# A change to a kernel

A Trainium2 kernel in raw Bass. Each change is traced through the code before it is run; then its result is given, and at the end why.

## The inputs

From the reference program:

~~~python
kernel_name = 'mk_gnn_preln_d4_gnn_r8_20fe96'
~~~

The reference program's inputs, by name, type and shape:

~~~text
x: float32 [6250, 128]
src: int32 [106250]
dst: int32 [106250]
L0_gnn_mlp_w1: float32 [256, 64]
L0_gnn_mlp_b1: float32 [64]
L0_gnn_mlp_w2: float32 [64, 1]
L0_gnn_mlp_b2: float32 [1]
L0_gnn_conv_w: float32 [128, 128]
L0_gnn_conv_b: float32 [128]
L1_gnn_W1: float32 [128, 256]
L1_gnn_b1: float32 [256]
L1_gnn_W2: float32 [256, 128]
L1_gnn_b2: float32 [128]
L2_gnn_Wm1: float32 [128, 256]
L2_gnn_bm1: float32 [256]
L2_gnn_Wm2: float32 [256, 128]
L2_gnn_bm2: float32 [128]
L2_gnn_Wn1: float32 [256, 256]
L2_gnn_bn1: float32 [256]
L2_gnn_Wn2: float32 [256, 128]
L2_gnn_bn2: float32 [128]
L3_gnn_W0: float32 [128, 128]
L3_gnn_b0: float32 [128]
L3_gnn_W1: float32 [128, 128]
L3_gnn_b1: float32 [128]
L3_gnn_W2: float32 [128, 128]
L3_gnn_b2: float32 [128]
~~~

## The kernel

This version passes the check below. Parts that the changes do not touch are left out, as marked.

~~~python
import concourse.bass as bass
from concourse import mybir
from contextlib import ExitStack
P = 128
N = 6250
E = 106250
D = 128
MH = 64
HID = 256
EPS = 1e-5
WIN_SHIFT = 7
NW = -(-N // P)
CB = 5
NC = -(-NW // CB)
NB = NC * CB
CN = CB * P
T = -(-E // P)
TC = -(-T // P)
TPAD = TC * P
STEPS = T + NW - 1
S = 4
RING = 6
# ... lines 23 to 25 left out
KEYS = 4
NORMS = 4
GROUPS = -(-STEPS // S)
# ... lines 29 to 34 stand in the diff
EARLIER = len(SETS) - 1
# ... lines 36 to 38 left out
RUN = 1024
RUN_TILES = RUN // P
RUNS = -(-E // RUN)
SLOTS = RUNS - 1
RA = RUNS // S
COLS = RUNS * RUN_TILES
# ... lines 45 to 56 left out
def after(eng, sem, value):
    if value > 0:
        eng.wait_ge(sem, value)
def pipeline(count, stages):
    for at in range(count + max(lag for lag, _ in stages)):
        for lag, stage in stages:
            if 0 <= at - lag < count:
                stage(at - lag)
class Own:
    def __init__(self, eng, sem):
        self.eng, self.sem, self.n = eng, sem, 0
    def done(self, instruction):
        instruction.then_inc(self.sem, 1)
        self.n += 1
    def wait(self):
        self.eng.wait_ge(self.sem, self.n)
def build(nc, a, out):
    f32, i32, bf16, f16 = mybir.dt.float32, mybir.dt.int32, mybir.dt.bfloat16, mybir.dt.float16
    ALU, ACT, AX = mybir.AluOpType, mybir.ActivationFunctionType, mybir.AxisListType
    ENG = mybir.EngineType
    table = nc.dram_tensor("table", (NB * P, MH + D), f32, kind="Internal").ap()
    h_rows = nc.dram_tensor("h_rows", (GROUPS, P, S * D), f32, kind="Internal").ap()
    low_list = nc.dram_tensor("low_list", (KPAD, P), bf16, kind="Internal").ap()
    edge_list = [nc.dram_tensor(n, (TPAD, P), i32, kind="Internal").ap() for n in ("src_list", "dst_list")]
    key_list = nc.dram_tensor("key_list", (KPAD, P), f32, kind="Internal").ap()
    adj = nc.dram_tensor("adj", (BLOCKS * P << ROW_BITS, 1), f16, kind="Internal").ap()
    adj_rows = adj.rearrange("(w p r) o -> w p (r o)", p=P, r=1 << ROW_BITS)
    with ExitStack() as ctx, ExitStack() as early:
        def sb(name, shape, dt=f32, at=ctx):
            return at.enter_context(nc.sbuf_tensor(name, shape, dt))
        def sem(name):
            return ctx.enter_context(nc.semaphore(name))
        x = sb("x", [P, NB, D])
        acc = sb("acc", [P, NB, D])
# ... lines 91 to 97 left out
        ident = sb("ident", [P, P])
# ... lines 99 to 102 left out
        room = spare_sum[:, :, :].rearrange("p c j -> p (c j)").bitcast(f32)
# ... lines 104 to 111 stand in the diff
        w_up2 = sb("w_L2_gnn_Wn1", [P, 2, HID])
        w_down = {n: sb("w_" + n, [P, 2, D]) for n in ("L1_gnn_W2", "L2_gnn_Wm2", "L2_gnn_Wn2")}
        b_row = {n: sb("b_" + n, [P, D]) for n in ("L0_gnn_conv_b", "L1_gnn_b2", "L2_gnn_bm2", "L2_gnn_bn2",
                                                   "L3_gnn_b0", "L3_gnn_b1", "L3_gnn_b2")}
        b_col = {n: sb("b_" + n, [P, 2]) for n in ("L1_gnn_b1", "L2_gnn_bm1", "L2_gnn_bn1")}
        b_mlp1 = sb("b_mlp1", [P, MH])
        w_mlp2 = sb("w_mlp2", [P, MH])
        b_mlp2 = sb("b_mlp2", [P, 1])
        half_b2 = sb("half_b2", [P, 1])
        src_of = sb("src_of", [P, KPAD], i32, early)
        local_dst = sb("local_dst", [P, KPAD], f32, early)
        window_of = sb("window_of", [P, KPAD], i32, early)
        weight = sb("weight", [P, KPAD], f32, early)
        tile_of = sb("tile_of", [P, TC], i32, early)
        h = sb("h", [P, NB, D], f32, early)
        dst_mlp = sb("dst_mlp", [P, NB, PARTS, MH], bf16, early)
        key = sb("key", [P, KPAD], f32, early)
        key_row = sb("key_row", [P, KEYS, S, P], f32, early)
        chunk_of = sb("chunk_of", [P, KPAD], f32, early)
# ... lines 131 to 145 left out
        ones = sb("ones", [P, P], f32, early)
# ... lines 147 to 153 left out
        rest = sb("rest", [P, 2, S], f32, early)
        weight_parts = sb("weight_parts", [P, 2, S, PARTS + 1], bf16, early)
        logit = sb("logit", [P, 2, S], f32, early)
        tanh_half = sb("tanh_half", [P, 2, S], f32, early)
# ... lines 158 to 176 stand in the diff
            onehot = sb("onehot", [P, SUMS, S, P], f32, turned)
# ... lines 178 to 201 left out
        stats_d = sb("stats_d", [P, nc.vector.BN_STATS_DIM])
# ... lines 203 to 212 stand in the diff
        ps_onehot_t = ps[:, 0:2 * BANK].bitcast(bf16).rearrange("p (r n) -> p r n", r=2)[:, :, 0:S * P].rearrange(
            "p r (s e) -> p r s e", s=S)
        ps_mlp = ps[:, 4 * BANK:6 * BANK].rearrange("p (r s m) -> p r s m", r=2, m=MH)
# ... lines 216 to 232 stand in the diff
        ps_down = ps[:, 5 * BANK:5 * BANK + D]
        def signals(name):
            return dict(
                fed=sem(name + "_fed"),
                turned=sem(name + "_turned"),
                turned_sb=sem(name + "_turned_sb"),
                multiplied=sem(name + "_multiplied"),
                taken=sem(name + "_taken"),
                written=sem(name + "_written"),
                stored=sem(name + "_stored"),
                variances=sem(name + "_variances"),
                roots=sem(name + "_roots"),
# ... lines 245 to 251 stand in the diff
        UPDATE = dict(kind="update", up=w_up2, up_b=b_col["L2_gnn_bn1"], down=w_down["L2_gnn_Wn2"])
# ... lines 253 to 255 left out
        LAYER = [GCN1, MESSAGE, UPDATE, GCN3A, GCN3B, GCN3C]
# ... lines 257 to 259 left out
        iotas = sem("iotas")
        prep = sem("prep")
        reached_set = sem("reached_set")
        tiles_counted = sem("tiles_counted")
        tile_of_set = sem("tile_of_set")
        steps_in = sem("steps_in")
        rows_f_set = sem("rows_f_set")
# ... lines 267 to 274 stand in the diff
        passed = sem("passed")
        inverses = sem("inverses")
        degree_roots = sem("degree_roots")
        in_sets_set = sem("in_sets_set")
        combined = sem("combined")
        spared = sem("spared")
        needed_counted = sem("needed_counted")
        needed_set = sem("needed_set")
        rows_n_set = sem("rows_n_set")
# ... lines 284 to 335 left out
        d_root = sem("d_root")
# ... lines 337 to 344 stand in the diff
            return range(SCATTERS * g // GROUPS, SCATTERS * (g + 1) // GROUPS)
# ... lines 346 to 366 left out
        def _(sp):
# ... lines 368 to 374 stand in the diff
            sp.wait_ge(pads_set, 2)
            for e, name in enumerate(("src", "dst")):
                sp.dma_start(rows_i[0:rest_rows, e, TC - 1, :],
# ... lines 378 to 397 stand in the diff
            sp.wait_ge(zero_set, 1)
            for g in range(GROUPS):
                rows_gathered(sp, g)
                sp.dma_start(h_rows[g].rearrange("p (s d) -> p s d", s=S), rows_0[:, g % RING, :, MH:MH + D]).then_inc(rows_kept[g % RING], 16)
# ... lines 402 to 439 left out
            for b in range(DB - 5, DB):
# ... lines 441 to 447 stand in the diff
        @block.gpsimd
        def _(pool):
            nc.gpsimd.iota(step_iota[:, :], [[1, KPAD]], base=0, channel_multiplier=0,
                           allow_small_or_imprecise_dtypes=True).then_inc(iotas, 1)
            nc.gpsimd.iota(tile_iota[:, :], [[P, TC]], base=0, channel_multiplier=1,
                           allow_small_or_imprecise_dtypes=True).then_inc(iotas, 1)
# ... lines 454 to 469 left out
            nc.gpsimd.affine_select(out=shift[:, :], in_=shift[:, :], compare_op=ALU.not_equal, fill=-1.0, base=1,
                                    pattern=[[-1, P]], channel_multiplier=1).then_inc(iotas, 1)
            nc.gpsimd.iota(dump[:, :], [[1, S]], base=DUMP * P, channel_multiplier=1 << ROW_BITS).then_inc(iotas, 1)
            nc.gpsimd.iota(dump_f[:, :], [[1, S]], base=DUMP * P, channel_multiplier=1 << ROW_BITS,
                           allow_small_or_imprecise_dtypes=True).then_inc(iotas, 1)
            nc.gpsimd.iota(spare_row[:, :, :], [[1, SLOTS], [0, RUN_TILES]], base=SPARE * P, channel_multiplier=0,
# ... lines 476 to 487 stand in the diff
                after(pool, rows_kept[g % RING], 16 * (g // RING))
                for s in range(S):
                    k = g * S + s
                    nc.gpsimd.indirect_dma_start(out=rows_0[:, g % RING, s, :], out_offset=None, in_=table[:, :],
                                                 in_offset=bass.IndirectOffsetOnAxis(ap=src_of[:, k:k + 1], axis=0)).then_inc(gathered[g % RING], 16)
            def scatter(g):
                pool.wait_ge(deduped, g + 1)
                for s in range(S):
                    k = g * S + s
# ... lines 497 to 503 stand in the diff
            for g in range(SCATTERS):
# ... lines 505 to 535 stand in the diff
                nc.scalar.copy(onehot_t[:, g % 2], ps_onehot_t[:, g % 2]).then_inc(e_turned_sb, 1)
# ... lines 537 to 540 left out
            def tanh_group(g):
                act.wait_ge(e_logit, g + 1)
                after(act, e_weight, g - 1)
# ... lines 544 to 550 stand in the diff
            nc.scalar.activation(dinv[:, :, :], dinv[:, :, :], ACT.Sqrt).then_inc(degree_roots, 1)
# ... lines 552 to 601 left out
                    take_root()
# ... lines 603 to 622 stand in the diff
            last.then_inc(nat_turned, 1)
# ... lines 624 to 645 stand in the diff
                    after(pe, p["turned_sb"], i)
                    for b in range(CB):
                        last = nc.tensor.transpose(ps_t[:, b * P:(b + 1) * P], chunk[:, b, :], ident[:, :])
                    last.then_inc(p["turned"], 1)
                def multiply(i):
                    after(pe, p["turned_sb"], i + 1)
                    after(pe, p["taken"], i)
                    for b in range(CB):
                        last = nc.tensor.matmul(ps_out[:, b, :], chunk_t[:, b * P:(b + 1) * P], p["conv"][:, :],
                                                start=True, stop=True)
                    last.then_inc(p["multiplied"], 1)
                pipeline(NC, [(0, turn), (1, multiply)])
# ... lines 658 to 690 left out
            def sum_rows(g):
                pe.wait_ge(onehots, GROUPS + g + 1)
                after(pe, added, (g - SUMS + 1) * S)
                pe.wait_ge(rows_back[g % RING], 16 * (g // RING + 1))
                for s in range(S):
                    last = nc.tensor.matmul(products[:, g % SUMS, s, :], onehot[:, g % SUMS, s, :], rows[:, g % RING, s, :],
# ... lines 697 to 705 stand in the diff
            pipeline(GROUPS, [(4, sum_degrees), (1, dst_half), (0, turn_onehots)])
# ... lines 707 to 769 left out
                    last = nc.tensor.matmul(ps_down, source_t[:, 0, :], one["conv"][:, :], start=True, stop=True)
# ... lines 771 to 797 left out
        def _(dve):
            made = [0]
            def link(instruction):
                made[0] += 1
                instruction.then_inc(prep, 1)
                dve.wait_ge(prep, made[0])
# ... lines 804 to 818 stand in the diff
                last = nc.vector.tensor_scalar(reached[:, c, :], step_iota[:, :], last_step[:, c:c + 1], None, ALU.is_gt)
            last.then_inc(reached_set, 1)
            for n in range(EARLIER):
# ... lines 822 to 837 stand in the diff
            dve.wait_ge(nat_changes, 1)
            nc.vector.tensor_scalar(changed[:, :].rearrange("p (h k) -> p h k", h=2), ps_changes, 0.0, None,
                                    ALU.not_equal).then_inc(changed_set, 1)
            of_runs = dst_nat[:, RUN_TILES:COLS].rearrange("p (n t) -> p n t", t=RUN_TILES)
# ... lines 842 to 851 stand in the diff
            nc.vector.tensor_copy(src_i[:, :], src_nat[:, :])
# ... lines 853 to 867 left out
            for k in range(2):
                at = COLS - 1 - (1 - k) * S
# ... lines 870 to 872 left out
            link(nc.vector.scalar_tensor_tensor(src_nat[:, :].rearrange("p (h k) -> p h k", h=2), ps_runs, float(1 << ROW_BITS),
                                                src_nat[:, :].rearrange("p (h k) -> p h k", h=2), ALU.mult, ALU.add))
# ... lines 875 to 893 stand in the diff
                return dinv[:, n, bass.ds(i * CB, CB)].unsqueeze(2).to_broadcast([P, CB, D])
            def row(b, m=D):
                return b[:, :].unsqueeze(1).to_broadcast([P, CB, m])
            def normalize(p, i, own, into):
                dve.sem_inc(passed, 1)
                for b in range(CB):
                    last = nc.vector.bn_stats(stats[:, b, :], x[:, bass.ds(i * CB + b, 1), :].rearrange("p o d -> p (o d)"))
                own.done(last)
                own.wait()
                dve.sem_inc(passed, 1)
                for b in range(CB):
                    last = nc.vector.bn_aggr(moments[:, b, :], stats[:, b, :])
                own.done(last)
                own.wait()
                nc.vector.tensor_scalar(rstd[:, :], moments[:, :, 1], EPS, None, ALU.add).then_inc(p["variances"], 1)
                after(dve, p["roots"], i + 1)
                own.done(nc.vector.reciprocal(rstd[:, :], rstd[:, :]))
                own.wait()
                for b in range(CB):
                    last = nc.vector.tensor_scalar(into[:, b, :], x[:, bass.ds(i * CB + b, 1), :].rearrange("p o d -> p (o d)"),
                                                   moments[:, b, 0:1], rstd[:, b:b + 1], ALU.subtract, ALU.mult)
                own.done(last)
                own.wait()
            def chunks(p, pre_item, post_item):
                own_pre, own_post = Own(dve, p["own_pre"]), Own(dve, p["own_post"])
                def pre_stage(i):
                    pre_item(i, own_pre)
                def post_stage(i):
                    after(dve, p["multiplied"], i + 1)
                    post_item(i, own_post)
                pipeline(NC, [(0, pre_stage), (1, post_stage)])
# ... lines 925 to 949 stand in the diff
# ... lines 950 to 983 left out
            def write_weights(g):
# ... lines 985 to 992 left out
                nc.vector.tensor_tensor(left, now, split[:, :, 0], ALU.subtract).then_inc(splitting, 1)
                dve.wait_ge(splitting, g * 4 + 3)
# ... lines 995 to 1001 stand in the diff
            for part in range(1, PARTS):
                nc.vector.tensor_tensor(deg[:, :, 0], deg[:, :, 0], deg[:, :, part], ALU.add).then_inc(inverses, 1)
                dve.wait_ge(inverses, part)
            both = deg[:, :, 0:PARTS + 1:PARTS].rearrange("p b c -> p c b")
            nc.vector.tensor_scalar(deg_ok[:, :, :], both, 1.0, 0.0, ALU.add, ALU.is_gt)
            nc.vector.tensor_scalar(dinv[:, :, :], both, 1.0, 1e-30, ALU.add, ALU.max).then_inc(inverses, 1)
# ... lines 1008 to 1055 left out
                nc.vector.tensor_tensor(chunk[:, :, :], some(acc, i), inverse(0, i), ALU.mult).then_inc(CONV0["fed"], 1)
# ... lines 1057 to 1071 left out
                nc.vector.tensor_tensor(to[2], table_f[:, :, :], to[1], ALU.subtract).then_inc(CONV0["written"], 1)
# ... lines 1073 to 1186 left out
~~~

## The check

Each version is built for the chip and then run in the instruction-level simulator with its race detector on. The run must end, and the outputs must be finite and agree with the reference within bounds. A version can fail by a data race, a semaphore race, a deadlock, NaN or inf, wrong values, a read of memory that it has not written, or a refusal by the build. The simulator fills memory that was never written with NaN and refuses most reads of bytes that still belong to an earlier tile.

## Change 1, to the kernel above

~~~diff
--- before.py
+++ after.py
@@ -29,6 +29,10 @@
 KPAD = TPAD
 FAR = 1 << 20
 PARTS = 3
+MB = 4
+MC = -(-NW // MB)
+STAT = ((0, 24), (24, NW))
+X_PIECES = ((0, 12), (12, 24), (24, 36), (36, N // P))
 assert KPAD >= GROUPS * S and 1 << WIN_SHIFT == P
 DB = -(-N // P)
 SETS = ((0, 28), (28, 38), (38, 44), (44, 47), (47, DB))
@@ -104,8 +108,23 @@
         chunk = room[:, 0:CN].rearrange("p (b d) -> p b d", b=CB)
         chunk_t = room[:, CN:2 * CN]
         table_f = room[:, 2 * CN:3 * CN].rearrange("p (b d) -> p b d", b=CB)
-        dst_rest, src_mlp = (room[:, 2 * CN + k * CB * MH:2 * CN + (k + 1) * CB * MH].rearrange("p (b m) -> p b m", b=CB)
-                             for k in range(2))
+        node_pre = room[:, 0:2 * MB * D].rearrange("p (r b d) -> p r b d", r=2, b=MB)
+        node_t = room[:, 2 * MB * D:4 * MB * D].rearrange("p (r n) -> p r n", r=2)
+        at = 4 * MB * D
+        dst_rest = room[:, at:at + MB * MH].rearrange("p (b m) -> p b m", b=MB)
+        at += MB * MH
+        node_stats = room[:, at:at + NW * nc.vector.BN_STATS_DIM].rearrange("p (b c) -> p b c", b=NW)
+        at += NW * nc.vector.BN_STATS_DIM
+        node_moments = room[:, at:at + NW * nc.vector.BN_AGGR_DIM].rearrange("p (b c) -> p b c", b=NW)
+        at += NW * nc.vector.BN_AGGR_DIM
+        node_rstd = room[:, at:at + NW]
+        at += NW
+        shift = room[:, at:at + P]
+        at += P
+        upto = room[:, at:at + P // 2].bitcast(bf16)
+        at += P // 2
+        ones_b = room[:, at:at + P // 2].bitcast(bf16)
+        assert at + P // 2 <= DB * P // 2
         w_mlp_cat = sb("w_mlp_cat", [P, 2 * MH])
         w_conv = {n: sb("w_" + n, [P, D]) for n in ("L0_gnn_conv_w", "L3_gnn_W0", "L3_gnn_W1", "L3_gnn_W2")}
         w_up = {n: sb("w_" + n, [P, HID]) for n in ("L1_gnn_W1", "L2_gnn_Wm1")}
@@ -158,19 +177,14 @@
         with ExitStack() as first:
             step_iota = sb("step_iota", [P, KPAD], f32, first)
             window_f = sb("window_f", [P, KPAD], f32, first)
-            shift = sb("shift", [P, P], f32, first)
-            upto = sb("upto", [P, P], bf16, first)
-            rows_n = sb("rows_n", [P, 2, TC, P], f32, first)
+            under_rows = sb("under_rows", [P, RING * S * (MH + D) - 2 * KPAD], f32, first)
+            carried = sb("carried", [P, SLOTS * RUN_TILES], f32, first)
+            spare_row = sb("spare_row", [P, SLOTS, RUN_TILES], f32, first)
+            place_n = sb("place_n", [P, KPAD], i32, first)
+            changed = sb("changed", [P, KPAD], bf16, first)
+            late = sb("late", [P, SLOTS], f32, first)
             src_nat = sb("src_nat", [P, KPAD], f32, first)
-            dst_nat = sb("dst_nat", [P, KPAD], f32, first)
-            changed = sb("changed", [P, KPAD], bf16, first)
-            carried = sb("carried", [P, SLOTS * RUN_TILES], f32, first)
-            late = sb("late", [P, EARLIER, SLOTS], f32, first)
-            spare_row = sb("spare_row", [P, SLOTS, RUN_TILES], f32, first)
-        place_n = step_iota.ap().bitcast(i32)
-        src_i, dst_i = (rows_n[:, e, :, :].rearrange("p c j -> p (c j)").bitcast(i32) for e in range(2))
-        low_i = src_i.rearrange("p (c j) -> p c j", c=TC)
-        low_b = rows_n[:, 1, :, :].rearrange("p c j -> p (c j)").bitcast(bf16)[:, 0:TC * P].rearrange("p (c j) -> p c j", c=TC)
+        dst_nat = weight
         key_rows = src_nat[:, :].rearrange("p (c j) -> p c j", c=TC)
         with ExitStack() as turned:
             rows = sb("rows", [P, RING, S, D], f32, turned)
@@ -203,10 +217,18 @@
         moments_d = sb("moments_d", [P, nc.vector.BN_AGGR_DIM])
         rstd_d = sb("rstd_d", [P, 1])
         zero16 = slot_of[:, :, :].rearrange("p w j -> p (w j)").bitcast(f16)
-        rows_i = h.ap().rearrange("p b d -> p (b d)").bitcast(i32)[:, 0:2 * TC * P].rearrange(
-            "p (e c j) -> p e c j", e=2, c=TC)
-        reached = acc.ap().rearrange("p b d -> p (b d)")[:, 0:TC * KPAD].rearrange("p (c k) -> p c k", c=TC)
-        rows_f = acc.ap().rearrange("p b d -> p (b d)")[:, 0:2 * TC * P].rearrange("p (e c j) -> p e c j", e=2, c=TC)
+        rows_i = key_row.ap().rearrange("p r s e -> p (r s e)").bitcast(i32)[:, 0:2 * TC * P].rearrange("p (e c j) -> p e c j", e=2, c=TC)
+        spot = acc.ap().rearrange("p b d -> p (b d)")
+        REACHED = TC * KPAD // 2
+        reached = spot[:, 0:REACHED].bitcast(bf16).rearrange("p (c k) -> p c k", c=TC)
+        rows_f = spot[:, 0:2 * TC * P].rearrange("p (e c j) -> p e c j", e=2, c=TC)
+        rows_s = rows_f.bitcast(i32)
+        low_i = spot[:, 2 * TC * P:3 * TC * P].bitcast(i32).rearrange("p (c j) -> p c j", c=TC)
+        low_b = spot[:, 3 * TC * P:3 * TC * P + TC * P // 2].bitcast(bf16).rearrange("p (c j) -> p c j", c=TC)
+        rows_n = rows_f
+        src_i, dst_i = (rows_n[:, e, :, :].rearrange("p c j -> p (c j)").bitcast(i32) for e in range(2))
+        src_mlp = spot[:, REACHED:REACHED + NW * MH].rearrange("p (b m) -> p b m", b=NW)
+        assert 3 * TC * P + TC * P // 2 <= REACHED and REACHED + NW * MH <= NB * D
         ps = ctx.enter_context(nc.psum_tensor("ps", [P, 4096], f32))
         BANK = 512
         products = ps[:, 0:SUMS * BANK].rearrange("p (r s d) -> p r s d", r=SUMS, s=S)
@@ -216,17 +238,19 @@
         ps_deg = ps[:, 6 * BANK:6 * BANK + NW * (PARTS + 1)]
         ps_inv = ps[:, 4 * BANK:8 * BANK].rearrange("p (r h n) -> p r h n", r=2, h=2)[:, :, :, 0:S // 2 * PARTS * DB].rearrange(
             "p r h (s t c) -> p r h s t c", s=S // 2, t=PARTS)
+        ps_node_t = ps[:, 0:2 * BANK].rearrange("p (r n) -> p r n", r=2)
+        ps_node = ps[:, 2 * BANK:4 * BANK].rearrange("p (r b d) -> p r b d", r=2, b=MB)
         ps_t = ps[:, 0:CN]
         ps_out = ps[:, 2 * BANK:2 * BANK + CN].rearrange("p (b d) -> p b d", b=CB)
-        ps_tile_halves = ps[:, 0:2 * BANK].rearrange("p (h k) -> p h k", h=2)[:, :, 0:KPAD // 2]
-        ps_tile_t = ps[:, 2 * BANK:2 * BANK + TC]
-        ps_edges = ps[:, 3 * BANK:3 * BANK + 2 * TC * P].rearrange("p (e k) -> p e k", e=2)
-        ps_changes = ps[:, 3 * BANK:5 * BANK].rearrange("p (h k) -> p h k", h=2)[:, :, 0:KPAD // 2]
-        ps_runs = ps[:, 5 * BANK:7 * BANK].rearrange("p (h k) -> p h k", h=2)[:, :, 0:KPAD // 2]
-        ps_keys = ps[:, 3 * BANK:3 * BANK + KPAD]
-        ps_carry_b = ps[:, 7 * BANK:7 * BANK + SLOTS]
-        ps_needed = ps[:, 7 * BANK + P + 1:7 * BANK + P + 1 + EARLIER]
-        ps_carry_p = ps[:, 7 * BANK + P:7 * BANK + P + 1]
+        ps_tile_halves = ps[:, 4 * BANK:6 * BANK].rearrange("p (h k) -> p h k", h=2)[:, :, 0:KPAD // 2]
+        ps_tile_t = ps[:, 6 * BANK:6 * BANK + TC]
+        ps_needed = ps[:, 6 * BANK + TC:6 * BANK + TC + EARLIER]
+        ps_edges = ps[:, 4 * BANK:4 * BANK + 2 * TC * P].rearrange("p (e k) -> p e k", e=2)
+        ps_changes = ps[:, 4 * BANK:6 * BANK].rearrange("p (h k) -> p h k", h=2)[:, :, 0:KPAD // 2]
+        ps_runs = ps_changes
+        ps_keys = ps[:, 4 * BANK:4 * BANK + KPAD]
+        ps_carry_b = ps[:, 6 * BANK:6 * BANK + SLOTS]
+        ps_carry_p = ps[:, 7 * BANK:7 * BANK + 1]
         ps_sum = [ps[:, k * BANK:k * BANK + PARTS * D] for k in range(3)]
         ps_turn = ps[:, 3 * BANK:3 * BANK + 2 * D].rearrange("p (n d) -> p n d", n=2)
         ps_up = ps[:, 4 * BANK:4 * BANK + 2 * D].rearrange("p (h d) -> p h d", h=2)
@@ -245,7 +269,6 @@
                 own_pre=sem(name + "_own_pre"),
                 own_post=sem(name + "_own_post"),
             )
-        MLP = dict(signals("mlp"), turned_as="relu", conv=w_mlp_cat)
         CONV0 = dict(signals("conv0"), conv=w_conv["L0_gnn_conv_w"])
         GCN1 = dict(kind="gcn1", up=w_up["L1_gnn_W1"], up_b=b_col["L1_gnn_b1"], down=w_down["L1_gnn_W2"])
         MESSAGE = dict(kind="message", up=w_up["L2_gnn_Wm1"], up_b=b_col["L2_gnn_bm1"], down=w_down["L2_gnn_Wm2"])
@@ -267,8 +290,22 @@
         edges_turned = sem("edges_turned")
         steps_set = sem("steps_set")
         x_pad_set = sem("x_pad_set")
-        x_in = sem("x_in")
+        x_in = [sem(f"x_in{k}") for k in range(len(X_PIECES))]
+        node_weights_in = sem("node_weights_in")
         weights_in = sem("weights_in")
+        variances = sem("variances")
+        roots_set = sem("roots_set")
+        node_own = sem("node_own")
+        node_fed = sem("node_fed")
+        h_set = sem("h_set")
+        node_turned = sem("node_turned")
+        node_turned_sb = sem("node_turned_sb")
+        node_multiplied = sem("node_multiplied")
+        first_parts = sem("first_parts")
+        node_taken = sem("node_taken")
+        src_mlp_set = sem("src_mlp_set")
+        node_left = sem("node_left")
+        node_table_stored = sem("node_table_stored")
         low_set = sem("low_set")
         low_stored = sem("low_stored")
         inverses_split = sem("inverses_split")
@@ -337,8 +374,12 @@
         d_own = sem("d_own")
         out_set = sem("out_set")
         out_stored = sem("out_stored")
-        LOADS = 2 + len(w_conv) + len(w_up) + len(w_down) + 1 + len(b_row) + 2 * len(b_col) + 3
+        NODE_LOADS = 5
+        LOADS = len(w_conv) + len(w_up) + len(w_down) + 1 + len(b_row) + 2 * len(b_col)
+        STEPS_READ = 8
         block = ctx.enter_context(nc.Block())
+        def node_blocks(i):
+            return i * MB, min((i + 1) * MB, NW)
         def rows_gathered(eng, g):
             eng.wait_ge(gathered[g % RING], 16 * S * (g // RING + 1))
         def counted(g):
@@ -368,7 +409,6 @@
             full = (TC - 1) * P
             rest_rows = E // P - full
             whole = N // P
-            sp.dma_start(x[:, 0:whole, :], a["x"][0:whole * P, :].rearrange("(b p) d -> p b d", p=P)).then_inc(x_in, 16)
             for e, name in enumerate(("src", "dst")):
                 sp.dma_start(rows_i[:, e, 0:TC - 1, :],
                              a[name][0:full * P].rearrange("(c p j) -> p c j", p=P, j=P)).then_inc(rows_in, 16)
@@ -378,20 +418,25 @@
                              a[name][full * P:(full + rest_rows) * P].rearrange("(p j) -> p j", j=P)).then_inc(rows_in, 16)
                 sp.dma_start(rows_i[rest_rows:rest_rows + 1, e, TC - 1, 0:E % P],
                              a[name][(full + rest_rows) * P:E].rearrange("(p j) -> p j", p=1)).then_inc(rows_in, 16)
+            for k, (b0, b1) in enumerate(X_PIECES):
+                sp.dma_start(x[:, b0:b1, :], a["x"][b0 * P:b1 * P, :].rearrange("(b p) d -> p b d", p=P)).then_inc(x_in[k], 16)
             sp.wait_ge(x_pad_set, 1)
-            sp.dma_start(x[0:N % P, whole, :], a["x"][whole * P:N, :]).then_inc(x_in, 16)
+            sp.dma_start(x[0:N % P, whole, :], a["x"][whole * P:N, :]).then_inc(x_in[-1], 16)
             sp.wait_ge(rows_in, 16 * 6)
             for e in range(2):
                 sp.dma_start(edge_list[e].rearrange("(c p) j -> p c j", p=P), rows_i[:, e, :, :]).then_inc(lists_stored, 16)
+            for i in range(MC):
+                b0, b1 = node_blocks(i)
+                to = table[b0 * P:b1 * P, :].rearrange("(b p) d -> p b d", p=P)
+                sp.wait_ge(h_set, i + 1)
+                sp.dma_start(to[:, :, MH:MH + D], h[:, b0:b1, :]).then_inc(node_table_stored, 16)
+                sp.wait_ge(src_mlp_set, i + 1)
+                sp.dma_start(to[:, :, 0:MH], src_mlp[:, b0:b1, :]).then_inc(node_table_stored, 16)
+                if i == STEPS_READ:
+                    sp.wait_ge(low_set, 1)
+                    sp.dma_start(low_list.rearrange("(c p) j -> p c j", p=P), low_b[:, :, :]).then_inc(low_stored, 16)
             sp.wait_ge(key_rows_set, 1)
             sp.dma_start(key_list.rearrange("(c p) j -> p c j", p=P), key_rows[:, :, :]).then_inc(keys_stored, 16)
-            sp.wait_ge(low_set, 1)
-            sp.dma_start(low_list.rearrange("(c p) j -> p c j", p=P), low_b[:, :, :]).then_inc(low_stored, 16)
-            for i in range(NC):
-                to = table[i * CN:(i + 1) * CN, :].rearrange("(b p) d -> p b d", p=P)
-                sp.wait_ge(MLP["written"], i + 1)
-                sp.dma_start(to[:, :, 0:MH], src_mlp[:, :, :]).then_inc(MLP["stored"], 16)
-                sp.dma_start(to[:, :, MH:MH + D], h[:, i * CB:(i + 1) * CB, :]).then_inc(MLP["stored"], 16)
             sp.wait_ge(keys_stored, 16)
             for n in range(counted(2).stop):
                 load_keys(sp, n)
@@ -441,7 +486,7 @@
                 sp.wait_ge(out_set, b + 1)
                 rows_here = min(P, N - b * P)
                 sp.dma_start(out[b * P:b * P + rows_here, :], x[0:rows_here, b, :]).then_inc(out_stored, 16)
-            sp.wait_ge(MLP["stored"], 32 * NC)
+            sp.wait_ge(node_table_stored, 32 * MC)
             sp.wait_ge(low_stored, 16)
             sp.wait_ge(lists_stored, 32)
             sp.wait_ge(out_stored, 16 * DB)
@@ -476,12 +521,13 @@
                            allow_small_or_imprecise_dtypes=True).then_inc(iotas, 1)
             nc.gpsimd.iota(chunk_iota[:, :, :], [[0, PARTS], [1, DB]], base=0, channel_multiplier=0,
                            allow_small_or_imprecise_dtypes=True).then_inc(iotas, 1)
+            nc.gpsimd.memset(ones_b, 1.0).then_inc(iotas, 1)
             nc.gpsimd.memset(zero16, 0.0).then_inc(zero_set, 1)
             pool.wait_ge(tile_of_set, 1)
             pool.wait_ge(lists_stored, 32)
             for e in range(2):
                 for c in range(TC):
-                    nc.gpsimd.indirect_dma_start(out=rows_i[:, e, c, :], out_offset=None, in_=edge_list[e][:, :],
+                    nc.gpsimd.indirect_dma_start(out=rows_s[:, e, c, :], out_offset=None, in_=edge_list[e][:, :],
                                                  in_offset=bass.IndirectOffsetOnAxis(ap=tile_of[:, c:c + 1], axis=0)).then_inc(steps_in, 16)
             def gather(g):
                 after(pool, e_pre, g - RING + 1)
@@ -497,7 +543,8 @@
                     after(pool, scattered[s], 16 * g)
                     nc.gpsimd.indirect_dma_start(out=adj[:, :], out_offset=bass.IndirectOffsetOnAxis(ap=place[:, k:k + 1], axis=0),
                                                  in_=count16[:, k:k + 1], in_offset=None, compute_op=ALU.add).then_inc(scattered[s], 16)
-            pool.wait_ge(MLP["stored"], 32 * NC)
+            pool.wait_ge(steps_set, 1)
+            pool.wait_ge(node_table_stored, 32 * MC)
             for g in range(GROUPS):
                 gather(g)
             pool.wait_ge(zeroed, 16 * (BLOCKS + 1))
@@ -505,31 +552,44 @@
                 scatter(g)
         @block.scalar
         def _(act):
-            loads = [(w_mlp_cat[:, 0:MH], a["L0_gnn_mlp_w1"][0:D, :]), (w_mlp_cat[:, MH:2 * MH], a["L0_gnn_mlp_w1"][D:2 * D, :])]
-            loads += [(w[:, :], a[n][:, :]) for n, w in list(w_conv.items()) + list(w_up.items())]
+            node_loads = [(w_mlp_cat[:, 0:MH], a["L0_gnn_mlp_w1"][0:D, :]), (w_mlp_cat[:, MH:2 * MH], a["L0_gnn_mlp_w1"][D:2 * D, :]),
+                          (b_mlp1[:, :], a["L0_gnn_mlp_b1"].partition_broadcast(P)),
+                          (w_mlp2[:, :], a["L0_gnn_mlp_w2"].rearrange("m o -> (m o)").partition_broadcast(P)),
+                          (b_mlp2[:, :], a["L0_gnn_mlp_b2"].partition_broadcast(P))]
+            for where, what in node_loads:
+                act.dma_start(where, what).then_inc(node_weights_in, 16)
+            loads = [(w[:, :], a[n][:, :]) for n, w in list(w_conv.items()) + list(w_up.items())]
             loads += [(w[:, :, :], a[n].rearrange("(h p) d -> p h d", p=P)) for n, w in list(w_down.items()) + [("L2_gnn_Wn1", w_up2)]]
             loads += [(b[:, :], a[n].partition_broadcast(P)) for n, b in b_row.items()]
             loads += [(b[:, k:k + 1], a[n][k * P:(k + 1) * P].rearrange("(p o) -> p o", o=1)) for n, b in b_col.items() for k in range(2)]
-            loads += [(b_mlp1[:, :], a["L0_gnn_mlp_b1"].partition_broadcast(P)),
-                      (w_mlp2[:, :], a["L0_gnn_mlp_w2"].rearrange("m o -> (m o)").partition_broadcast(P)),
-                      (b_mlp2[:, :], a["L0_gnn_mlp_b2"].partition_broadcast(P))]
             for where, what in loads:
                 act.dma_start(where, what).then_inc(weights_in, 16)
+            for n, (b0, b1) in enumerate(STAT):
+                act.wait_ge(variances, n + 1)
+                nc.scalar.activation(node_rstd[:, b0:b1], node_rstd[:, b0:b1], ACT.Sqrt).then_inc(roots_set, 1)
+            def relu_nodes(i):
+                b0, b1 = node_blocks(i)
+                act.wait_ge(node_fed, i + 1)
+                nc.scalar.activation(h[:, b0:b1, :], node_pre[:, i % 2, 0:b1 - b0, :], ACT.Relu).then_inc(h_set, 1)
+            def copy_nodes(i):
+                b0, b1 = node_blocks(i)
+                act.wait_ge(node_turned, i + 1)
+                after(act, node_multiplied, i - 1)
+                nc.scalar.activation(node_t[:, i % 2, 0:(b1 - b0) * P], ps_node_t[:, i % 2, 0:(b1 - b0) * P], ACT.Relu).then_inc(node_turned_sb, 1)
+            def take_first_part(i):
+                b0, b1 = node_blocks(i)
+                act.wait_ge(node_multiplied, i + 1)
+                nc.scalar.copy(dst_mlp[:, b0:b1, 0, :], ps_node[:, i % 2, 0:b1 - b0, MH:2 * MH]).then_inc(first_parts, 1)
+            pipeline(MC, [(0, relu_nodes), (0, copy_nodes), (1, take_first_part)])
             def dense(p):
                 def copy_turned(i):
                     after(act, p["turned"], i + 1)
                     after(act, p["multiplied"], i)
-                    if p.get("turned_as") == "relu":
-                        nc.scalar.activation(chunk_t[:, :], ps_t, ACT.Relu).then_inc(p["turned_sb"], 1)
-                    else:
-                        nc.scalar.copy(chunk_t[:, :], ps_t).then_inc(p["turned_sb"], 1)
+                    nc.scalar.copy(chunk_t[:, :], ps_t).then_inc(p["turned_sb"], 1)
                 def take_roots(i):
                     after(act, p["variances"], i + 1)
                     nc.scalar.activation(rstd[:, :], rstd[:, :], ACT.Sqrt).then_inc(p["roots"], 1)
-                if p is MLP:
-                    pipeline(NC, [(0, take_roots), (0, copy_turned)])
-                else:
-                    pipeline(NC, [(0, copy_turned), (1, take_roots)])
+                pipeline(NC, [(0, copy_turned), (1, take_roots)])
             def copy_onehot(g):
                 act.wait_ge(e_turned, g + 1)
                 after(act, e_dst, g - 1)
@@ -544,7 +604,6 @@
                 nc.scalar.activation(tanh_half[:, g % 2], logit[:, g % 2], ACT.Tanh, bias=half_b2[:, 0:1],
                                      scale=0.5).then_inc(e_tanh, 1)
             act.wait_ge(weights_in, 16 * LOADS)
-            dense(MLP)
             act.wait_ge(steps_set, 1)
             pipeline(GROUPS, [(1, copy_onehot), (3, tanh_group), (2, gelu_group)])
             act.wait_ge(inverses, PARTS)
@@ -603,20 +662,45 @@
             behind(LAYERS - 1, DB - 1)
         @block.tensor
         def _(pe):
-            pe.wait_ge(iotas, 15)
+            pe.wait_ge(iotas, 16)
             pe.wait_ge(reached_set, 1)
             for k0 in range(0, KPAD, KPAD // 2):
                 for c in range(TC):
-                    nc.tensor.matmul(ps_tile_halves[:, k0 // (KPAD // 2), :], ones[:, :], reached[:, c, k0:k0 + KPAD // 2],
+                    nc.tensor.matmul(ps_tile_halves[:, k0 // (KPAD // 2), :], ones_b, reached[:, c, k0:k0 + KPAD // 2],
                                      start=(c == 0), stop=(c == TC - 1))
             for k in range(TC):
                 for c in range(TC):
-                    last = nc.tensor.matmul(ps_tile_t[:, k:k + 1], reached[:, c, k * P:(k + 1) * P], ones[:, 0:1],
+                    last = nc.tensor.matmul(ps_tile_t[:, k:k + 1], reached[:, c, k * P:(k + 1) * P], ones_b[:, 0:1],
                                             start=(c == 0), stop=(c == TC - 1))
             last.then_inc(tiles_counted, 1)
             pe.wait_ge(in_sets_set, 1)
             nc.tensor.matmul(ps_needed, ones[:, :], in_sets_p[:, :], start=True, stop=True).then_inc(needed_counted, 1)
+            def turn_nodes(i):
+                b0, b1 = node_blocks(i)
+                pe.wait_ge(node_fed, i + 1)
+                after(pe, node_turned_sb, i - 1)
+                for b in range(b1 - b0):
+                    last = nc.tensor.transpose(ps_node_t[:, i % 2, b * P:(b + 1) * P], node_pre[:, i % 2, b, :], ident[:, :])
+                last.then_inc(node_turned, 1)
+            def multiply_nodes(i):
+                b0, b1 = node_blocks(i)
+                pe.wait_ge(node_turned_sb, i + 1)
+                after(pe, node_taken, i - 1)
+                after(pe, first_parts, i - 1)
+                for b in range(b1 - b0):
+                    last = nc.tensor.matmul(ps_node[:, i % 2, b, :], node_t[:, i % 2, b * P:(b + 1) * P], w_mlp_cat[:, :], start=True, stop=True)
+                last.then_inc(node_multiplied, 1)
+            def turn_steps(i):
+                if i == STEPS_READ:
+                    pe.wait_ge(rows_f_set, 1)
+                    for e in range(2):
+                        for c in range(TC):
+                            last = nc.tensor.transpose(ps_edges[:, e, c * P:(c + 1) * P], rows_f[:, e, c, :], ident[:, :])
+                    last.then_inc(edges_turned, 1)
+            pe.wait_ge(node_weights_in, 16 * NODE_LOADS)
+            pipeline(MC, [(0, turn_nodes), (1, multiply_nodes), (1, turn_steps)])
             pe.wait_ge(rows_n_set, 1)
+            pe.wait_ge(steps_set, 1)
             for e in range(2):
                 for c in range(TC):
                     last = nc.tensor.transpose(ps_edges[:, e, c * P:(c + 1) * P], rows_n[:, e, c, :], ident[:, :])
@@ -624,22 +708,17 @@
             pe.wait_ge(nat_set, 1)
             ends = dst_nat[:, RUN_TILES - 1:RUN_TILES - 1 + RUN_TILES * SLOTS:RUN_TILES]
             for k in range(2):
-                nc.tensor.matmul(ps_changes[:, k, :], shift[:, :], dst_nat[:, k * (KPAD // 2):(k + 1) * (KPAD // 2)], start=True, stop=True)
+                nc.tensor.matmul(ps_changes[:, k, :], shift, dst_nat[:, k * (KPAD // 2):(k + 1) * (KPAD // 2)], start=True, stop=True)
             nc.tensor.matmul(ps_carry_b, ident[:, P - 1:P].to_broadcast([P, P]), ends, start=True, stop=True)
             nc.tensor.matmul(ps_carry_p[0:SLOTS, :], ends, ident[:, P - 1:P], start=True, stop=True).then_inc(nat_changes, 1)
             pe.wait_ge(changed_set, 1)
             for k in range(2):
-                last = nc.tensor.matmul(ps_runs[:, k, :], upto[:, :], changed[:, k * (KPAD // 2):(k + 1) * (KPAD // 2)], start=True, stop=True)
+                last = nc.tensor.matmul(ps_runs[:, k, :], upto, changed[:, k * (KPAD // 2):(k + 1) * (KPAD // 2)], start=True, stop=True)
             last.then_inc(runs_counted, 1)
             pe.wait_ge(keys_set, 1)
             for c in range(TC):
                 last = nc.tensor.transpose(ps_keys[:, c * P:(c + 1) * P], key[:, c * P:(c + 1) * P], ident[:, :])
             last.then_inc(keys_turned, 1)
-            pe.wait_ge(rows_f_set, 1)
-            for e in range(2):
-                for c in range(TC):
-                    last = nc.tensor.transpose(ps_edges[:, e, c * P:(c + 1) * P], rows_f[:, e, c, :], ident[:, :])
-            last.then_inc(edges_turned, 1)
             def dense(p):
                 def turn(i):
                     after(pe, p["fed"], i + 1)
@@ -697,9 +776,6 @@
                                             start=True, stop=True)
                 last.then_inc(summed, 1)
             pe.wait_ge(weights_in, 16 * LOADS)
-            pe.wait_ge(steps_set, 1)
-            dense(MLP)
-            pe.wait_ge(MLP["taken"], NC)
             pe.wait_ge(zero_set, 1)
             add_no_degrees(True)
             pe.wait_ge(degrees_set, 1)
@@ -804,15 +880,15 @@
             nc.vector.memset(rows_i[:, 0, TC - 1, :], 0).then_inc(pads_set, 1)
             nc.vector.memset(rows_i[:, 1, TC - 1, :], FAR).then_inc(pads_set, 1)
             nc.vector.memset(x[:, N // P:NB, :], 0.0).then_inc(x_pad_set, 1)
+            nc.vector.memset(h[:, NW:NB, :], 0.0)
             nc.vector.memset(deg[:, :, :], 0.0)
             nc.vector.memset(key[:, COLS:KPAD], 0.0)
             nc.vector.memset(place[:, COLS:KPAD], 0)
             link(nc.vector.memset(weight_parts[:, :, :, :], 1.0))
             dve.wait_ge(rows_in, 16 * 6)
-            nc.vector.tensor_copy(rows_n[:, :, :, :], rows_i[:, :, :, :]).then_inc(rows_n_set, 1)
             link(nc.vector.tensor_scalar(last_window_i[:, :], rows_i[:, 1, :, P - 1], WIN_SHIFT, None, ALU.arith_shift_right))
             link(nc.vector.tensor_copy(last_window[:, :], last_window_i[:, :]))
-            dve.wait_ge(iotas, 15)
+            dve.wait_ge(iotas, 16)
             link(nc.vector.scalar_tensor_tensor(last_step[:, :], last_window[:, :], float(NW - 1), tile_iota[:, :],
                                                 ALU.min, ALU.add))
             for c in range(TC):
@@ -822,16 +898,79 @@
                 last = nc.vector.tensor_scalar(in_sets[:, n, :], last_window[:, :], float(SETS[n][1]), None, ALU.is_lt)
             link(last)
             nc.vector.tensor_reduce(in_sets_p[:, :], in_sets[:, :, :], AX.X, ALU.add).then_inc(in_sets_set, 1)
+            def node_stats_of(n):
+                for b in range(*STAT[n]):
+                    last = nc.vector.bn_stats(node_stats[:, b, :], x[:, b, :])
+                link(last)
+                for b in range(*STAT[n]):
+                    last = nc.vector.bn_aggr(node_moments[:, b, :], node_stats[:, b, :])
+                link(last)
+                b0, b1 = STAT[n]
+                nc.vector.tensor_scalar(node_rstd[:, b0:b1], node_moments[:, b0:b1, 1], EPS, None, ALU.add).then_inc(variances, 1)
+            def invert_roots(n):
+                b0, b1 = STAT[n]
+                dve.wait_ge(roots_set, n + 1)
+                link(nc.vector.reciprocal(node_rstd[:, b0:b1], node_rstd[:, b0:b1]))
+            for k in range(2):
+                dve.wait_ge(x_in[k], 16)
+            node_stats_of(0)
+            dve.wait_ge(tiles_counted, 1)
+            nc.vector.tensor_copy(tile_of[:, :], ps_tile_t).then_inc(tile_of_set, 1)
+            dve.wait_ge(x_in[2], 16)
+            dve.wait_ge(x_in[3], 32)
+            node_stats_of(1)
+            invert_roots(0)
+            link(nc.vector.tensor_tensor(window_f[:, :].rearrange("p (h k) -> p h k", h=2),
+                                         step_iota[:, :].rearrange("p (h k) -> p h k", h=2), ps_tile_halves, ALU.subtract))
+            nc.vector.tensor_copy(window_of[:, :], window_f[:, :])
             dve.wait_ge(needed_counted, 1)
             link(nc.vector.tensor_copy(needed[:, :], ps_needed))
             link(nc.vector.tensor_scalar(needed[:, :], needed[:, :], BATCH_SHIFT, None, ALU.arith_shift_right))
             link(nc.vector.tensor_scalar(needed[:, :], needed[:, :], float(16 * RUN_TILES), float(16 * RUN_TILES), ALU.mult, ALU.add))
             nc.vector.tensor_scalar(needed[:, :], needed[:, :], 16 * SCATTERS, None, ALU.min).then_inc(needed_set, 1)
-            dve.wait_ge(tiles_counted, 1)
-            nc.vector.tensor_copy(tile_of[:, :], ps_tile_t).then_inc(tile_of_set, 1)
-            link(nc.vector.tensor_tensor(window_f[:, :].rearrange("p (h k) -> p h k", h=2),
-                                         step_iota[:, :].rearrange("p (h k) -> p h k", h=2), ps_tile_halves, ALU.subtract))
-            nc.vector.tensor_copy(window_of[:, :], window_f[:, :])
+            invert_roots(1)
+            left = [0]
+            def leave(instruction):
+                left[0] += 1
+                instruction.then_inc(node_left, 1)
+                dve.wait_ge(node_left, left[0])
+            def norm_nodes(i):
+                b0, b1 = node_blocks(i)
+                after(dve, node_turned, i - 1)
+                after(dve, h_set, i - 1)
+                for b in range(b0, b1):
+                    last = nc.vector.tensor_scalar(node_pre[:, i % 2, b - b0, :], x[:, b, :], node_moments[:, b, 0:1], node_rstd[:, b:b + 1],
+                                                   ALU.subtract, ALU.mult)
+                last.then_inc(node_fed, 1)
+            def split_nodes(i):
+                b0, b1 = node_blocks(i)
+                rest = dst_rest[:, 0:b1 - b0, :]
+                dve.wait_ge(node_multiplied, i + 1)
+                nc.vector.tensor_tensor(src_mlp[:, b0:b1, :], ps_node[:, i % 2, 0:b1 - b0, 0:MH],
+                                        b_mlp1[:, :].unsqueeze(1).to_broadcast([P, b1 - b0, MH]), ALU.add).then_inc(src_mlp_set, 1)
+                dve.wait_ge(first_parts, i + 1)
+                nc.vector.tensor_tensor(rest, ps_node[:, i % 2, 0:b1 - b0, MH:2 * MH], dst_mlp[:, b0:b1, 0, :], ALU.subtract).then_inc(node_taken, 1)
+                dve.wait_ge(node_taken, i + 1)
+                leave(nc.vector.tensor_copy(dst_mlp[:, b0:b1, 1, :], rest))
+                leave(nc.vector.tensor_tensor(dst_mlp[:, b0:b1, 2, :], rest, dst_mlp[:, b0:b1, 1, :], ALU.subtract))
+            def read_steps(i):
+                if i == STEPS_READ:
+                    dve.wait_ge(steps_in, 16 * 2 * TC)
+                    link(nc.vector.tensor_scalar(low_i[:, :, :], rows_s[:, 0, :, :], P - 1, None, ALU.bitwise_and))
+                    nc.vector.tensor_copy(low_b[:, :, :], low_i[:, :, :]).then_inc(low_set, 1)
+                    nc.vector.tensor_copy(rows_f, rows_s).then_inc(rows_f_set, 1)
+            def take_steps(i):
+                if i == STEPS_READ:
+                    dve.wait_ge(edges_turned, 1)
+                    link(nc.vector.tensor_copy(src_of[:, :], ps_edges[:, 0, :]))
+                    nc.vector.scalar_tensor_tensor(local_dst[:, :], window_f[:, :], -float(P), ps_edges[:, 1, :],
+                                                   ALU.mult, ALU.add).then_inc(steps_set, 1)
+            dve.wait_ge(node_weights_in, 16 * NODE_LOADS)
+            pipeline(MC, [(0, norm_nodes), (0, read_steps), (2, split_nodes), (3, take_steps)])
+            nc.vector.tensor_copy(rows_n, rows_i).then_inc(rows_n_set, 1)
+            link(nc.vector.tensor_scalar(place_n[:, :], src_of[:, :], WIN_SHIFT, None, ALU.arith_shift_right))
+            nc.vector.tensor_copy(chunk_of[:, :], place_n[:, :])
+            link(nc.vector.tensor_scalar(half_b2[:, :], b_mlp2[:, :], 0.5, None, ALU.mult))
             dve.wait_ge(nat_turned, 1)
             nc.vector.tensor_copy(src_nat[:, :], ps_edges[:, 0, :])
             nc.vector.tensor_copy(dst_nat[:, :], ps_edges[:, 1, :]).then_inc(nat_set, 1)
@@ -842,10 +981,11 @@
             in_runs = carried[:, :].rearrange("p (n t) -> p n t", t=RUN_TILES)
             nc.vector.tensor_copy(carry_p[0:SLOTS, :], ps_carry_p[0:SLOTS, :])
             nc.vector.tensor_tensor(in_runs, of_runs, ps_carry_b.unsqueeze(2).to_broadcast([P, SLOTS, RUN_TILES]), ALU.is_equal)
-            for n in range(EARLIER):
-                link(nc.vector.tensor_scalar(late[:, n, :], ps_carry_b, float(P * SETS[n][1]), float(P), ALU.is_ge, ALU.mult))
-                link(nc.vector.tensor_tensor(spare_row[:, :, :], spare_row[:, :, :],
-                                             late[:, n, :].unsqueeze(2).to_broadcast([P, SLOTS, RUN_TILES]), ALU.add))
+            link(nc.vector.tensor_scalar(late[:, :], ps_carry_b, float(P * SETS[0][1]), None, ALU.is_ge))
+            for n in range(1, EARLIER):
+                link(nc.vector.scalar_tensor_tensor(late[:, :], ps_carry_b, float(P * SETS[n][1]), late[:, :], ALU.is_ge, ALU.add))
+            link(nc.vector.scalar_tensor_tensor(spare_row[:, :, :], late[:, :].unsqueeze(2).to_broadcast([P, SLOTS, RUN_TILES]), float(P),
+                                                spare_row[:, :, :], ALU.mult, ALU.add))
             link(nc.vector.tensor_tensor(spare_row[:, :, :], spare_row[:, :, :], of_runs, ALU.subtract))
             link(nc.vector.tensor_tensor(spare_row[:, :, :], spare_row[:, :, :], in_runs, ALU.mult))
             link(nc.vector.tensor_tensor(of_runs, of_runs, spare_row[:, :, :], ALU.add))
@@ -875,19 +1015,6 @@
             nc.vector.tensor_copy(by_group(key), by_tile(src_nat)).then_inc(keys_set, 1)
             dve.wait_ge(keys_turned, 1)
             nc.vector.tensor_copy(key_rows[:, :, :].rearrange("p c j -> p (c j)"), ps_keys).then_inc(key_rows_set, 1)
-            dve.wait_ge(steps_in, 16 * 2 * TC)
-            nc.vector.tensor_copy(rows_f, rows_i[:, :, :, :]).then_inc(rows_f_set, 1)
-            link(nc.vector.tensor_scalar(low_i[:, :, :], rows_i[:, 0, :, :], P - 1, None, ALU.bitwise_and))
-            nc.vector.tensor_copy(low_b[:, :, :], low_i[:, :, :]).then_inc(low_set, 1)
-            dve.wait_ge(edges_turned, 1)
-            link(nc.vector.tensor_copy(src_of[:, :], ps_edges[:, 0, :]))
-            nc.vector.scalar_tensor_tensor(local_dst[:, :], window_f[:, :], -float(P), ps_edges[:, 1, :],
-                                           ALU.mult, ALU.add).then_inc(steps_set, 1)
-            link(nc.vector.tensor_scalar(place_n[:, :], src_of[:, :], WIN_SHIFT, None, ALU.arith_shift_right))
-            nc.vector.tensor_copy(chunk_of[:, :], place_n[:, :])
-            dve.wait_ge(weights_in, 16 * LOADS)
-            link(nc.vector.tensor_scalar(half_b2[:, :], b_mlp2[:, :], 0.5, None, ALU.mult))
-            dve.wait_ge(x_in, 32)
             def some(t, i):
                 return t[:, bass.ds(i * CB, CB), :]
             def inverse(n, i):
@@ -925,25 +1052,6 @@
             def take(p, i, instruction):
                 instruction.then_inc(p["taken"], 1)
                 after(dve, p["taken"], i + 1)
-            def mlp_pre(i, own):
-                after(dve, MLP["turned"], i)
-                normalize(MLP, i, own, chunk)
-                nc.vector.tensor_scalar(some(h, i), chunk[:, :, :], 0.0, None, ALU.max).then_inc(MLP["fed"], 1)
-            def mlp_post(i, own):
-                after(dve, MLP["stored"], i * 32)
-                nc.vector.tensor_tensor(src_mlp[:, :, :], ps_out[:, :, 0:MH], row(b_mlp1, MH), ALU.add).then_inc(MLP["written"], 1)
-                own.done(nc.vector.tensor_copy(dst_rest[:, :, :], ps_out[:, :, MH:2 * MH]))
-                own.wait()
-                for part in range(PARTS):
-                    to = dst_mlp[:, bass.ds(i * CB, CB), part, :]
-                    if part < PARTS - 1:
-                        own.done(nc.vector.tensor_copy(to, dst_rest[:, :, :]))
-                        own.wait()
-                        own.done(nc.vector.tensor_tensor(dst_rest[:, :, :], dst_rest[:, :, :], to, ALU.subtract))
-                        own.wait()
-                    else:
-                        nc.vector.tensor_copy(to, dst_rest[:, :, :]).then_inc(MLP["taken"], 1)
-            chunks(MLP, mlp_pre, mlp_post)
             def dedupe(n):
                 j = n % 2
                 dve.wait_ge(key_row_in[n % KEYS], 16 * (n // KEYS + 1))
@@ -995,7 +1103,6 @@
                 nc.vector.tensor_copy(split[:, :, 1], left).then_inc(splitting, 1)
                 dve.wait_ge(splitting, g * 4 + 4)
                 nc.vector.tensor_tensor(split[:, :, 2], left, split[:, :, 1], ALU.subtract).then_inc(e_weight, 1)
-            dve.wait_ge(steps_set, 1)
             pipeline(GROUPS, [(4, write_weights), (3, reduce_logits), (2, add_halves), (0, write_onehots)])
             dve.wait_ge(degrees_set, 2)
             link(nc.vector.tensor_copy(deg[:, 0:NW, :], ps_deg.rearrange("p (w c) -> p w c", w=NW)))
~~~

### Trace

1. Hunks in order. Constants: NW = DB = 49, NB = 50, TC = 7, KPAD = 896, SLOTS = 103, MC = 13, EARLIER = 4.
- New constants `MB`, `MC`, `STAT`, `X_PIECES`.
- `room` is recut into `node_pre`, `node_t`, `dst_rest`, the node statistics, `shift`, `upto`, `ones_b`.
- The `first` scope is reordered, gains `under_rows` and `place_n`; `dst_nat` becomes `weight`.
- `rows_i` moves into `key_row`; `reached` (now bf16), `rows_f`, `rows_s`, `rows_n`, `low_i`, `low_b`, `src_mlp` share `acc`.
- PSUM: `ps_node_t` banks 0-1, `ps_node` 2-3, `ps_tile_halves` 4-5, `ps_tile_t` and `ps_needed` 6, `ps_edges` 4-7, `ps_changes`, `ps_runs`, `ps_keys` 4-5, `ps_carry_b` 6, `ps_carry_p` 7.
- `MLP` goes; four `x_in` and the node semaphores come; `NODE_LOADS`, `LOADS`, `STEPS_READ`.
- SP loads `x` in pieces and stores `table` per node group.
- Pool sets `ones_b`, gathers into `rows_s`, and waits on `steps_set`.
- ACT, PE and DVE get the node pipeline; the step reading moves inside it; the reads of `ps_tile_t` and `ps_needed` swap order; `late` is summed in place.

2. Asserts and space. In `room`, `at` reaches 2048 + 256 = 2304 before the statistics, and the other pieces add 49 + 128 + 64 + 64 = 305. The limit is 49·128/2 = 3136, which leaves 527 words, or 10 per block, for the two BN widths; those widths are not printed. In `acc`, REACHED = 3136, 2688 + 448 = 3136 and 3136 + 49·64 = 6272 ≤ 6400. `rows_i` needs 1792 of the 2048 words of `key_row`. The `first` scope grows from 32304 to 34396 bytes; the SBUF total cannot be formed, as allocations are left out. Semaphores: 12 removed, 18 added.

3. Operands. `ones_b` and `reached` are both bf16, the outputs fp32. Each `ps_node` matmul writes 128 columns within one bank, and `ps_tile_halves` writes 448. No added DVE instruction has two PSUM tensor inputs, and the pool touches no PSUM. The build has no printed reason to refuse.

4. Bank 6. `ps_tile_t` is columns 3072-3078 and `ps_needed` is columns 3079-3082, both on all 128 partitions. PE runs `last.then_inc(tiles_counted, 1)`, then `pe.wait_ge(in_sets_set, 1)`, then `nc.tensor.matmul(ps_needed, ...)`. DVE increments `in_sets_set`, runs `node_stats_of(0)`, then `dve.wait_ge(tiles_counted, 1)` and `nc.vector.tensor_copy(tile_of[:, :], ps_tile_t)`. Does anything order that copy against the `ps_needed` matmul?
- Copy after matmul would need `needed_counted`. `dve.wait_ge(needed_counted, 1)` now stands after the copy, past `node_stats_of(1)` and `window_of`. The waits between the `in_sets_set` increment and the copy are `x_in[0]`, `x_in[1]`, `prep` and `tiles_counted`, and none follows the matmul.
- Matmul after copy would need `tile_of_set` on PE. PE waits only on `in_sets_set`, which is raised before the copy.
- The old code had these views in banks 2 and 7 and waited on `needed_counted` first; both guards are gone.

The Trainium skill, "PSUM — Partial Sum Buffer", states that two engines on one bank and quadrant collide even at different columns, and that the guard must go by bank and not by address. A PE write and a DVE read of bank 6 are unordered on every schedule, both released by `tiles_counted`. The data itself survives, since `start=True` clears bits only.

5. Banks 2-3. `take_first_part(i)` on ACT waits `node_multiplied >= i + 1` and reads `ps_node[:, i % 2, ..., MH:2 * MH]`. `split_nodes(i)` on DVE waits for the same value and reads `ps_node[:, i % 2, ..., 0:MH]`; `dve.wait_ge(first_parts, i + 1)` comes only after that read. Does another wait order them? For i = 0, DVE is at trip 2, where `norm_nodes(2)` waits `h_set >= 1` and `node_turned >= 1`. ACT issues `take_first_part(0)` at trip 1, after `relu_nodes(1)`, so `h_set >= 1` does not cover it. For i = 6 the wait is `h_set >= 7`, which is `relu_nodes(6)`, again before the take. For i = 12 no norm precedes. The same page of the Trainium skill counts a ScalarE read against a VectorE read as a collision, so this is a second unordered pair, in bank 2 + i % 2, met later than step 4.

6. Ring reuse in the node pipeline. `norm_nodes(2)` rewrites slot 0 after `node_turned >= 1` and `h_set >= 1`, the two readers of group 0. `turn_nodes(2)` waits `node_turned_sb >= 1`. `copy_nodes(2)` waits `node_multiplied >= 1`. `multiply_nodes(2)` waits `node_taken >= 1` and `first_parts >= 1`; the `src_mlp` read precedes the `node_taken` instruction in DVE's FIFO. Group 12 covers block 48 only, and every slice uses `b1 - b0` = 1. `dst_rest` is reused after two `leave` waits. These hold.

7. Deadlock at `STEPS_READ` = 8? DVE trip 8 waits `steps_in >= 224` (14 gathers). The pool needs `tile_of_set` and `lists_stored >= 32`, both raised before the node loops. PE trip 9 runs `turn_nodes(9)` (`node_fed >= 10`, DVE trip 9), `multiply_nodes(8)` (`node_taken >= 7`, DVE trip 8), then `turn_steps(8)`. DVE takes `edges_turned` at trip 11. SP's `low_set` wait at i = 8 is met from DVE trip 8. No cycle forms.

8. Aliases in `acc`. The gather into `rows_s` (words 0-1791) overwrites `reached`; the chain `tiles_counted`, `tile_of_set`, pool orders it. `low_i` (1792-2687) and `low_b` (2688-3135) are written after DVE's own `tiles_counted` wait. The in-place `tensor_copy(rows_f, rows_s)` follows the linked `bitwise_and`. `tensor_copy(rows_n, rows_i)` follows `dve.wait_ge(edges_turned, 1)` and misses `low_b`, which SP may still be storing. `load_keys` overwrites `rows_i` only after `key_rows_set`, which follows `steps_in`, hence `lists_stored`, and `rows_n_set`.

9. Banks 4-7 later. `turn_steps` waits `rows_f_set`, raised after DVE's linked reads of `ps_tile_halves` and `ps_needed`. The second transposes wait `steps_set`, carried by the last read of `ps_edges`. `ps_runs` follows `changed_set`, which the read of `ps_changes` raises. While PE writes banks 4-5, DVE reads banks 6 and 7, which are different banks.

10. Counts and removed waits. `x_in[0]` and `x_in[1]` cover blocks 0-23; `x_in[3] >= 32` covers blocks 36-47 and block 48. `node_weights_in` is waited at 80 = 5·16, and `node_table_stored` at 416 = 13·32, both full counts. `iotas` rises by one for `ones_b`. `half_b2` is written after `steps_set`, but its reader waits `e_logit`, which DVE raises later. `local_dst` lost its `steps_set` wait on DVE and has links behind it. `step_iota`, `window_f` and `under_rows` total 18432 bytes, the size of a ring of 6·4·192 words, and `pool.wait_ge(steps_set, 1)` follows the last read of `window_f`; the allocation of `rows_0` is left out.

11. Block 49 of `dst_mlp` and `table` is no longer written; the reader `dst_half` is left out, as are the writes made under the names `acc` and `spare_sum`.

12. Forecast. The build is expected to pass and no wait cycle was found. The first fault is the unordered PE write and DVE read of bank 6 in step 4, present on every schedule and early in the run. The ACT and DVE reads of banks 2-3 in step 5 come second. The version should fail as a PSUM bank conflict, a data race.

Verdict before the run: it fails with a data race (chance of passing: 14 in 100).

### Result

The version failed with a data race.

~~~text
PsumBankConflict: PSUM bank conflict (core 0): DVE READ(ps) and the earlier PE WRITE(ps) both use PSUM bank 6, partitions 0-31, and nothing orders them: the earlier instruction is PE instruction #64 and engine DVE is only synchronized with PE instructions through #63.
Prior Instruction I-16465 :  PE Matmult wait:S[in_sets_set]>=1 out=[dt.float32@ps_set+3079:[[4096, 128], [1, 4]]] in=[dt.float32@in_sets_p_set:[[4, 128], [1, 4]], dt.float32@ones_set:[[128, 128], [1, 128]]] start_tensor_calc=True stop_tensor_calc=True tile_size=(128, 128) tile_position=(0, 0)  update:S[needed_counted]++1
Current Instruction I-71134 : DVE TensorCopy wait:S[tiles_counted]>=1 out=[dt.int32@tile_of_set:[[7, 128], [1, 7]]] in=[dt.float32@ps_set+3072:[[4096, 128], [1, 7]]]  update:S[tile_of_set]++1
Prior Instruction Traceback:
  File
~~~

## Trying a fix

Step 4 found this fault. The PE write at column 3079 is the `ps_needed` matmul, instruction #64; the DVE read at 3072 copies `ps_tile_t`, synchronized through #63 by `tiles_counted`. Both use bank 6. `needed_counted` must precede that copy. Step 5's reads need `first_parts` earlier too.

~~~diff
--- before.py
+++ after.py
@@ -916,4 +916,5 @@
             node_stats_of(0)
             dve.wait_ge(tiles_counted, 1)
+            dve.wait_ge(needed_counted, 1)
             nc.vector.tensor_copy(tile_of[:, :], ps_tile_t).then_inc(tile_of_set, 1)
             dve.wait_ge(x_in[2], 16)
@@ -924,5 +925,4 @@
                                          step_iota[:, :].rearrange("p (h k) -> p h k", h=2), ps_tile_halves, ALU.subtract))
             nc.vector.tensor_copy(window_of[:, :], window_f[:, :])
-            dve.wait_ge(needed_counted, 1)
             link(nc.vector.tensor_copy(needed[:, :], ps_needed))
             link(nc.vector.tensor_scalar(needed[:, :], needed[:, :], BATCH_SHIFT, None, ALU.arith_shift_right))
@@ -947,7 +947,7 @@
                 rest = dst_rest[:, 0:b1 - b0, :]
                 dve.wait_ge(node_multiplied, i + 1)
+                dve.wait_ge(first_parts, i + 1)
                 nc.vector.tensor_tensor(src_mlp[:, b0:b1, :], ps_node[:, i % 2, 0:b1 - b0, 0:MH],
                                         b_mlp1[:, :].unsqueeze(1).to_broadcast([P, b1 - b0, MH]), ALU.add).then_inc(src_mlp_set, 1)
-                dve.wait_ge(first_parts, i + 1)
                 nc.vector.tensor_tensor(rest, ps_node[:, i % 2, 0:b1 - b0, MH:2 * MH], dst_mlp[:, b0:b1, 0, :], ALU.subtract).then_inc(node_taken, 1)
                 dve.wait_ge(node_taken, i + 1)
~~~

The moved `needed_counted` wait puts the `tile_of` copy behind the `ps_needed` matmul, which needs only `in_sets_set`, already raised. The moved `first_parts` wait puts both DVE reads of `ps_node` behind the ACT read. No count or space changes, and neither wait closes a cycle. The remaining risk is a later fault in left-out lines, such as those that relied on the removed `MLP` waits; passing is somewhat likelier than not. Chance of passing: 66 in 100.

The patched version passed the check.

The run confirms that the patched version passes; its two moved waits were not tested apart, and it was not run on a chip. The patch cures the bank 6 fault and orders the ACT and DVE reads of `ps_node`, which may not overlap in one bank and quadrant; the copy into `tile_of` waits for one more matmul. "`needed_counted` must precede that copy" is too strong: putting the views in separate banks would also do. Nor must `first_parts` come earlier: an ACT wait on `src_mlp_set` before its read would order step 5's reads as well. The matmul "needs only `in_sets_set`" leaves out PE's queue order.

## Why change 1 failed

The rule comes from the Trainium skill, "PSUM — Partial Sum Buffer": two engines must not access one bank and quadrant at once, even at disjoint columns, and two readers count as well. Before the change the two views stood in different banks, and the wait on `needed_counted` came ahead of the copy; the change put both views in bank 6 and moved that wait behind the copy. On a chip an overlap raises `PSUM_COLLISION` and can give the reader wrong data; whether the two overlap in time was not run.

The trace in hindsight. Step 4 decided it and named the pair in the message, with the right columns. Two of its phrases are false. "both released by `tiles_counted`": the matmul waits on `in_sets_set` and follows the `tiles_counted` matmul only in queue order. "The data itself survives": clearing bits spares the data, but a colliding read can return wrong data on a chip. The conclusion stands. Step 9 holds for the reads of `ps_carry_b` and `ps_carry_p`, which use other banks than the `ps_runs` matmuls. The result settles step 2's doubts: the BN widths, SBUF total and semaphore count passed the build. The failing run did not reach step 5; the patched version orders those reads, and their failure alone was not run. Steps 10 and 11 rested partly on left-out lines, and the pass of the patched version shows no fault there.

To carry over. When a change repacks PSUM views or moves a PSUM read ahead of a wait in raw Bass, list the views per bank and 32-partition quadrant and check that each pair of accesses by different engines to the same bank and quadrant is ordered by semaphores, disjoint columns and two readers included.
